# Tanh-gated cross-attention followed by a quantized gated feed-forward block

A Trainium2 kernel in Tile, and a series of changes to it. Each change is traced through the code, then its result is given.

The kernel handles 4096 tokens of width 512 as 32 tiles of 128 partitions: attention against a short context first, then a gate, up and down feed-forward with block-quantized weights and integer activations. TensorE forms the products in PSUM; the gate, up and most down products use a seven-product block scheme whose partial sums ScalarE copies from PSUM and VectorE adds. Large SBUF tiles share the 20 slots of tag `s8` in pool `big`, while the first residual, the raw gate and up values and the gate integers pass through DRAM tiles. Semaphores and slots follow from the recorded reads and writes of each tile, and tiles of one tag take their slots in code order. The gate and up stage stands under `tc.manual_schedule(engines={mybir.EngineType.PE})`, and a few instructions elsewhere are pinned with `tc.keep_in_program_order`.

## The inputs

The reference program's inputs, by name, type and shape:

~~~text
x: float32 [4, 1024, 512]
ctx_1024: float32 [4, 64, 512]
g_xattn: float32 [1]
g_ffn: float32 [1]
L0_xattn_w_q: float32 [512, 1024]
L0_xattn_w_k: float32 [512, 1024]
L0_xattn_w_v: float32 [512, 1024]
L0_xattn_w_o: float32 [1024, 512]
L0_ffn_w_gate: float32 [1536, 512]
L0_ffn_w_up: float32 [1536, 512]
L0_ffn_w_down: float32 [512, 1536]
~~~

## The kernel

This version passes the check below. Parts that the changes do not touch are left out, as marked.

~~~python
from contextlib import ExitStack
import concourse.bass as bass
import concourse.tile as tile
from concourse import bass_isa, mybir
from concourse._compat import with_exitstack
F32 = mybir.dt.float32
I16 = mybir.dt.int16
I32 = mybir.dt.int32
U16 = mybir.dt.uint16
AF = mybir.ActivationFunctionType
ALU = mybir.AluOpType
AX = mybir.AxisListType
PSUM = bass.MemoryType.PSUM
DRAM = bass.MemoryType.DRAM
P = 128
EPS = 1e-5
MAGIC = 12582912.0
ACT_QMAX = 32767.0
W_QMAX = 7.0
@with_exitstack
def kernel_body(
    ctx: ExitStack,
# ... lines 23 to 35 left out
):
    nc = tc.nc
    B, S, H = x.shape
    KL = ctx_in.shape[1]
    D = 64
    INNER = w_q.shape[1]
    NH = INNER // D
    I = w_gate.shape[0]
    T = B * S
    NT = T // P
    TPB = S // P
    HC = H // P
    HP = NH // 2
    IC = I // P
    TB = 512
    NTB = T // TB
    UI = 2
    UPB = IC // UI
    NU = NTB * UPB
    UW = UI * TB
    CT = B * KL
    QB = 32
    NQB = H // QB
    GRP = 4
    NG = NT // GRP
    NJ = TB // P
    HH = H // 2
    NS = 20
    RAW = 4
    NV = NU // 2
    RW = 32
    BL = 32
    UPE = 4
    xf = x.flatten_outer_dims()
    of = out.flatten_outer_dims()
    const = ctx.enter_context(tc.tile_pool(name="const", bufs=1))
    dram = ctx.enter_context(tc.tile_pool(name="dram", bufs=1, space=DRAM))
    big = ctx.enter_context(tc.tile_pool(name="big", bufs=NS))
    def slot(shape, name, dtype=F32):
        return big.tile(shape, dtype, name=name, tag="s8")
    ident = const.tile([P, P], F32, name="ident")
    cmask = const.tile([P, KL], F32, name="cmask")
    nc.gpsimd.memset(cmask, 0.0)
    nc.gpsimd.affine_select(
        out=cmask, in_=cmask, compare_op=ALU.is_ge, fill=-10000.0, base=0,
        pattern=[[-1, KL]], channel_multiplier=1,
    )
    am_x = const.tile([P, NT], F32, name="am_x")
    am_gate = const.tile([P, NU], F32, name="am_gate")
    am_up = const.tile([P, NU + 2], F32, name="am_up")
    am_gs = const.tile([P, NU], F32, name="am_gs")
    am_p = const.tile([P, NU + 2], F32, name="am_p")
    am_o = const.tile([P, NU + 2], F32, name="am_o")
    top_gate = const.tile([P, 4 * NV], F32, name="top_gate")
    count = [const.tile([P, NU + 2], F32, name=f"count{k}") for k in range(2)]
    mv1 = const.tile([P, NT, 2], F32, name="mv1")
    mv2 = const.tile([P, NT, 2], F32, name="mv2")
    rstd1 = const.tile([P, NT], F32, name="rstd1")
    rstd2 = const.tile([P, NT], F32, name="rstd2")
    x1_d = [dram.tile([P, H], F32, name=f"x1_d{t}") for t in range(NT)]
    xq_d = [dram.tile([P, HC, TB], F32, name=f"xq_d{tb}") for tb in range(NTB)]
    ts_d = [dram.tile([P, 4, HC // 2, TB], F32, name=f"ts_d{tp}") for tp in range(NTB // 2)]
    gate_d = [dram.tile([P, UW], F32, name=f"gate_d{u}") for u in range(NU)]
    up_d = dram.tile([NU, P, UW], F32, name="up_d")
    gsi_d = dram.tile([NU, P, UW], I16, name="gsi_d")
    def rstd_of(pool, parts, tag):
        n = sum(dst.shape[1] for dst, _ in parts)
        ve = pool.tile([P, n], F32, name=f"ve_{tag}", tag="ve")
        at = 0
        for dst, var in parts:
            nc.vector.tensor_scalar(ve[:, at : at + dst.shape[1]], var, EPS, None, ALU.add)
            at += dst.shape[1]
        s = pool.tile([P, n], F32, name=f"s_{tag}", tag="vs")
        nc.scalar.activation(s, ve, AF.Sqrt)
        r = pool.tile([P, n], F32, name=f"r_{tag}", tag="vr")
        nc.vector.reciprocal(r, s)
        nc.vector.tensor_tensor(r, ve, r, ALU.mult)
        nc.vector.tensor_tensor(s, s, r, ALU.add)
        nc.vector.tensor_scalar(s, s, 0.5, None, ALU.mult)
        at = 0
        for dst, _ in parts:
            nc.vector.reciprocal(dst, s[:, at : at + dst.shape[1]])
            at += dst.shape[1]
    def over_all(parts, name):
        m = const.tile([P, len(parts)], F32, name=f"m_{name}")
        for k, am in enumerate(parts):
            nc.vector.tensor_reduce(m[:, k : k + 1], am, AX.X, ALU.max)
        a = const.tile([P, len(parts)], F32, name=f"a_{name}")
        nc.gpsimd.partition_all_reduce(a, m, P, bass_isa.ReduceOp.max)
        return a
    def act_scale(a, unit, name):
        s = const.tile([P, 1], F32, name=f"sc_{name}")
        if unit is not None:
            v = const.tile([P, 1], F32, name=f"v_{name}")
            nc.vector.tensor_scalar(v, a, unit, None, ALU.mult)
            a = v
        nc.vector.tensor_scalar(s, a, 1.0 / ACT_QMAX, 1e-12, ALU.mult, ALU.max)
        inv = const.tile([P, 1], F32, name=f"inv_{name}")
        nc.vector.reciprocal(inv, s)
        if unit is not None:
            nc.vector.tensor_scalar(inv, inv, unit, None, ALU.mult)
        return s, inv
    def dequantized(pool, src, w, name, in_order=False):
        nc.sync.dma_start(out=w, in_=src)
        wb = w.rearrange("p (n k) -> p n k", k=QB)
        am = pool.tile([P, NQB], F32, name=f"wam_{name}", tag="wam")
        ins = nc.vector.tensor_reduce(am, wb, AX.X, ALU.max, apply_absolute_value=True)
        if in_order:
            tc.keep_in_program_order(ins)
        nc.vector.tensor_scalar(am, am, 1.0 / W_QMAX, 1e-12, ALU.mult, ALU.max)
        inv = pool.tile([P, NQB], F32, name=f"winv_{name}", tag="winv")
        nc.vector.reciprocal(inv, am)
        shape = [P, NQB, QB]
        nc.vector.tensor_tensor(wb, wb, inv.unsqueeze(2).to_broadcast(shape), ALU.mult)
        nc.vector.tensor_scalar(w, w, MAGIC, MAGIC, ALU.add, ALU.subtract)
        nc.vector.tensor_tensor(wb, wb, am.unsqueeze(2).to_broadcast(shape), ALU.mult)
    def turned(ps, w, dst):
        for j in range(4):
            nc.tensor.transpose(ps[:, j, :], w[:, j * P : (j + 1) * P], ident)
        nc.scalar.copy(dst, ps)
    def weight_chunk(pool, psp, src, dst, name, in_order):
        w = pool.tile([P, H], F32, name=f"w_{name}", tag="wraw")
        dequantized(pool, src, w, name, in_order)
        turned(psp.tile([P, 4, P], F32, name=f"wps_{name}", tag="tr"), w, dst)
    wgT, wuT, wd, wdT, up_chunks = [], [], [], [], []
    def gate_chunk(pool, psp, oc):
        if oc % 4 == 0:
            wgT.append(slot([P, HC, 4 * P], f"wgT{oc // 4}"))
        cols = slice((oc % 4) * P, (oc % 4 + 1) * P)
        weight_chunk(
            pool, psp, w_gate[oc * P : (oc + 1) * P, :], wgT[-1][:, :, cols], f"g{oc}", oc < 2
        )
    def up_chunk(psp, w):
        oc = len(up_chunks)
        up_chunks.append(oc)
        if oc % 4 == 0:
            wuT.append(slot([P, HC, 4 * P], f"wuT{oc // 4}"))
        cols = slice((oc % 4) * P, (oc % 4 + 1) * P)
        turned(psp.tile([P, 4, P], F32, name=f"wps_u{oc}", tag="tr"), w, wuT[-1][:, :, cols])
    def down_chunk(pool, k):
        if k % 4 == 0:
            wd.append(slot([P, 4, H], f"wd{k // 4}"))
        cc, rc = divmod(k, H // P)
        dequantized(
            pool, w_down[rc * P : (rc + 1) * P, cc * H : (cc + 1) * H], wd[cc][:, rc, :], f"d{k}"
        )
    def down_turned(psp):
        for cc in range(IC // 4):
            wdT.append(slot([P, 4, H], f"wdT{cc}"))
            for rc in range(H // P):
                turned(
                    psp.tile([P, 4, P], F32, name=f"wps_d{cc}_{rc}", tag="tr"), wd[cc][:, rc, :],
                    wdT[cc][:, :, rc * P : (rc + 1) * P],
                )
                yield
    LO, HI = slice(0, HC // 2), slice(HC // 2, HC)
    add, sub = ALU.add, ALU.subtract
    def weight_sums(wT, into, p, name):
        if p % 2 == 0:
            into.append(slot([P, 2, 3, HC // 2, P], f"s{name}{p // 2}"))
        w = wT[p // 2]
        c0 = slice((p % 2) * 2 * P, (p % 2) * 2 * P + P)
        c1 = slice((p % 2) * 2 * P + P, (p % 2 + 1) * 2 * P)
        a11, a12, a21, a22 = w[:, LO, c0], w[:, HI, c0], w[:, LO, c1], w[:, HI, c1]
        s1, s2, s4 = (into[-1][:, p % 2, k] for k in range(3))
        nc.vector.tensor_tensor(s1, a21, a22, add)
        nc.vector.tensor_tensor(s2, s1, a11, sub)
        nc.vector.tensor_tensor(a21, a11, a21, sub)
        nc.vector.tensor_tensor(s4, a12, s2, sub)
        return {1: a11, 2: a12, 3: s4, 4: a22, 5: s1, 6: s2, 7: a21}
    xg = {}
    def load_group(g):
        xg[g] = slot([P, GRP, H], f"xg{g}")
        nc.sync.dma_start(
            out=xg[g],
            in_=xf[g * GRP * P : (g + 1) * GRP * P].rearrange("(i p) h -> p i h", p=P),
        )
    def stats(pool, src, dst, tag, in_order=False):
        st = pool.tile([P, 6], F32, name=f"st_{tag}", tag="st")
        ins = nc.vector.bn_stats(st, src)
        if in_order:
            tc.keep_in_program_order(ins)
        nc.vector.bn_aggr(dst, st)
    def group_stats(pool, g, in_order=False):
        for i in range(GRP):
            stats(pool, xg[g][:, i, :], mv1[:, g * GRP + i, :], f"a{g}_{i}", in_order)
    def of_group(g):
        return slice(g * GRP, (g + 1) * GRP)
    m_all, vwo = [], []
    tanh_g = []
    pools = ctx.enter_context(ExitStack())
    pa = pools.enter_context(tc.tile_pool(name="pa", bufs=2))
    ps_tr = pools.enter_context(tc.tile_pool(name="ps_tr", bufs=3, space=PSUM))
    def normed(t):
        g, i = divmod(t, GRP)
        xn = pa.tile([P, H], F32, name=f"xn{t}", tag="xn")
        nc.vector.tensor_scalar(
            xn, xg[g][:, i, :], mv1[:, t, 0:1], rstd1[:, t : t + 1], ALU.subtract, ALU.mult
        )
        ps = ps_tr.tile([P, 4, P], F32, name=f"ps_xn{t}", tag="tr")
        for hc in range(HC):
            nc.tensor.transpose(ps[:, hc, :], xn[:, hc * P : (hc + 1) * P], ident)
        xnT = pa.tile([P, HC, P], F32, name=f"xnT{t}", tag="xnT")
        nc.scalar.copy(xnT, ps)
        return xnT
    with tc.tile_pool(name="su", bufs=1) as su, tc.tile_pool(
        name="ps_mm", bufs=5, space=PSUM
    ) as ps_mm:
        cols, rows = (su.tile([P, BL], F32, name=f"{n}_no") for n in ("col", "row"))
        nc.vector.memset(rows, 1.0)
        nc.vector.tensor_tensor_scan(cols, rows, rows, 0.0, ALU.mult, ALU.add)
        nc.vector.transpose(rows, cols)
        nc.vector.memset(ident, 0.0)
        for k in range(P // BL):
            w = slice(k * BL, (k + 1) * BL)
            nc.vector.tensor_tensor(ident[w, w], cols[w], rows[w], ALU.is_equal)
        for k, (first, step) in enumerate(((1, 1), (NU * P, -1))):
            ci = su.tile([P, NU], I32, name=f"ci{k}", tag="ci")
            nc.gpsimd.iota(ci, pattern=[[step * P, NU]], base=first, channel_multiplier=step)
            nc.gpsimd.tensor_copy(count[k][:, :NU], ci)
        c_sb = slot([P, CT // P, H], "c_sb")
        nc.sync.dma_start(
            out=c_sb, in_=ctx_in.flatten_outer_dims().rearrange("(g p) h -> p g h", p=P)
        )
        def load_weight(w, name):
            parts = []
            v = w.rearrange("(c p) n -> p c n", p=P)
            n = v.shape[1] // 2
            for k in range(2):
                parts.append(slot([P, n, v.shape[2]], f"{name}{k}"))
                nc.sync.dma_start(out=parts[-1], in_=v[:, k * n : (k + 1) * n, :])
            return parts
        wk = load_weight(w_k, "wk_sb")
        wq = load_weight(w_q, "wq_sb")
        for i, g in enumerate((g_xattn, g_ffn)):
            g1 = const.tile([1, 1], F32, name=f"g1_{i}")
            nc.sync.dma_start(out=g1, in_=g.unsqueeze(0))
            gb = const.tile([P, 1], F32, name=f"gb_{i}")
            nc.gpsimd.partition_broadcast(gb, g1)
            tg = const.tile([P, 1], F32, name=f"tg_{i}")
            nc.scalar.activation(tg, gb, AF.Tanh)
# ... lines 277 to 281 left out
        for g in range(CT // P):
            ps = ps_tr.tile([P, 4, P], F32, name=f"ps_c{g}", tag="tr")
# ... lines 284 to 286 left out
        def of_ctx(w, q, name):
            ps = ps_mm.tile([P, 2, CT], F32, name=f"ps_{name}{q}", tag="mm")
            for i in range(2):
                cols = slice((2 * q + i) * P, (2 * q + i + 1) * P)
                for hc in range(HC):
                    nc.tensor.matmul(
                        ps[:, i, :], w[hc // 2][:, hc % 2, cols], ctxT[:, hc, :],
                        start=(hc == 0), stop=(hc == HC - 1),
                    )
            return ps
        kT = slot([P, HP, CT], "kT")
        for q in range(HP // 2):
# ... lines 299 to 304 left out
        def query_turned(hp):
            ps = ps_tr.tile([P, 4, P], F32, name=f"ps_wq{hp}", tag="tr")
            for hc in range(HC):
                tc.keep_in_program_order(
                    nc.tensor.transpose(
                        ps[:, hc, :], wq[hc // 2][:, hc % 2, hp * P : (hp + 1) * P], ident
                    )
                )
            nc.vector.tensor_copy(wqT[hp // 4][:, hp % 4, :], ps.rearrange("p c n -> p (c n)"))
        query_turned(0)
        xnT = {}
        for hp in range(HP):
            if hp + 1 < HP:
                query_turned(hp + 1)
            else:
                for t in range(2):
                    xnT[t] = normed(t)
            for h2 in range(HC // 2):
                two = [
                    ps_mm.tile([P, 2, CT], F32, name=f"ps_m{hp}_{h2}_{j}", tag="mm")
                    for j in range(2)
                ]
                for i in range(2):
                    hc = 2 * h2 + i
                    for j in range(2):
                        half = slice(j * D, (j + 1) * D)
                        nc.tensor.matmul(
                            two[j][:, i, :],
                            wqT[hp // 4][half, hp % 4, hc * P : (hc + 1) * P], kT[half, hp, :],
                            start=True, stop=True,
                        )
                for j in range(2):
                    for b in range(B):
                        at = (hp % 4) * P + (j if b % 2 == 0 else 1 - j) * D
                        dst = m_all[b][hp // 4][:, 2 * h2 : 2 * h2 + 2, at : at + D]
                        src = two[j][:, :, b * KL : (b + 1) * KL]
                        if j == 0:
                            nc.scalar.copy(dst, src)
                        else:
                            nc.vector.tensor_copy(dst, src)
            if hp % 2 == 1:
                ps = of_ctx(wv, hp // 2, "v")
# ... lines 347 to 352 left out
        for a in range(B // 2):
            for hp in range(HP):
                for b in (2 * a, 2 * a + 1):
                    ps = ps_mm.tile([P, H], F32, name=f"ps_vo{b}_{hp}", tag="mm")
# ... lines 357 to 370 left out
    with tc.tile_pool(name="ps_s", bufs=2, space=PSUM) as ps_s, tc.tile_pool(
        name="ps_o", bufs=1, space=PSUM
    ) as ps_o:
        def scores(t, xnT):
            sc = ps_s.tile([P, INNER], F32, name=f"sc{t}", tag="sc")
            for n in range(INNER // 512):
                for hc in range(HC):
                    nc.tensor.matmul(
                        sc[:, n * 512 : (n + 1) * 512], xnT[:, hc, :],
                        m_all[t // TPB][n][:, hc, :], start=(hc == 0), stop=(hc == HC - 1),
                    )
            return sc
        def attend(t, sc):
            b = t // TPB
            g, i = divmod(t, GRP)
            e = pa.tile([P, NH, KL], F32, name=f"e{t}", tag="e")
# ... lines 387 to 392 left out
            mx = pa.tile([P, NH], F32, name=f"mx{t}", tag="mx")
# ... lines 394 to 398 left out
            sm = pa.tile([P, NH], F32, name=f"sm{t}", tag="sm")
            nc.vector.tensor_reduce(sm, e, AX.X, ALU.add)
            rs = pa.tile([P, NH], F32, name=f"rs{t}", tag="rs")
# ... lines 402 to 406 left out
            eT = pa.tile([P, HP, P], F32, name=f"eT{t}", tag="eT")
            for q in range(HP // 4):
                ps = ps_tr.tile([P, 4, P], F32, name=f"ps_e{t}_{q}", tag="tr")
# ... lines 410 to 413 left out
            po = ps_o.tile([P, H], F32, name=f"po{t}", tag="po")
# ... lines 415 to 423 left out
        def renormed(t):
# ... lines 425 to 427 left out
            xn = pa.tile([P, H], F32, name=f"xm{t}", tag="xm")
# ... lines 429 to 434 left out
            ps = ps_tr.tile([P, 4, P], F32, name=f"ps_xm{t}", tag="tr")
# ... lines 436 to 441 left out
        for t in range(NT):
# ... lines 443 to 472 left out
            if t >= last:
                oc = t - last
                w = pa.tile([P, H], F32, name=f"w_eu{oc}", tag="wup", bufs=UPE)
# ... lines 476 to 481 left out
    with tc.tile_pool(name="praw", bufs=RAW) as praw, tc.tile_pool(
        name="ps_g", bufs=2, space=PSUM
    ) as ps_g, tc.manual_schedule(engines={mybir.EngineType.PE}):
        raw_of = {}
        def unit_steps(v, a, b, name, sums, done):
            bank = {
                k: ps_g.tile([P, TB], F32, name=f"{k}{name}{v}", tag=k) for k in ("pp", "pq", "pn")
            }
            r0, r1 = (
                praw.tile([P, UI, TB], F32, name=f"raw_{name}{v}_{k}", tag="raw") for k in range(2)
            )
            raw_of[name] = (r0, r1)
            def prod(k, at, start):
                for h in range(HC // 2):
                    nc.tensor.matmul(
                        bank[at], a[k][:, h, :], b[k][:, h, :],
                        start=start and h == 0, stop=h == HC // 2 - 1, skip_group_check=True,
                    )
            def m1():
                prod(1, "pp", True)
                nc.scalar.copy(r0[:, 1, :], bank["pp"])
            def m5():
                prod(5, "pn", True)
            def m2():
                prod(2, "pp", False)
                nc.scalar.copy(r0[:, 0, :], bank["pp"])
            def m6():
                prod(6, "pq", True)
                nc.vector.tensor_tensor(r1[:, 0, :], bank["pq"], r0[:, 1, :], add)
            def m7():
                prod(7, "pq", False)
                nc.vector.tensor_tensor(r1[:, 1, :], bank["pq"], r0[:, 1, :], add)
                sums(r1[:, 1, :], bank["pn"], v, 1)
            def m4():
                prod(4, "pq", False)
                sums(r0[:, 1, :], bank["pq"], v, 2)
                done(r0, v, 0)
            def m3():
                prod(3, "pn", False)
                sums(r1[:, 0, :], bank["pn"], v, 3)
                done(r1, v, 1)
            return [m1, m5, m2, m6, m7, m4, m3]
        tail = []
        def interleaved(steps):
            m1, m5, m2, m6, *rest = steps
            for k, step in enumerate((m1, m5, m2, m6)):
                step()
                if k < len(tail):
                    tail[k]()
            tail[:] = rest
        def unit_of(v, k):
            tp, p = divmod(v, UPB)
            return (2 * tp + k) * UPB + p
        au, su_t = [], []
        with tc.tile_pool(name="pb", bufs=2) as pb, tc.tile_pool(
            name="ps_tr2", bufs=2, space=PSUM
        ) as ps_tr:
            def on_dve(tb, h):
                v = xT[tb][:, h, :]
                nc.vector.tensor_scalar(v, v, inv_x, MAGIC, ALU.mult, ALU.add)
                nc.vector.tensor_scalar(v, v, MAGIC, None, ALU.subtract)
            def on_act(tb, h):
                v = xT[tb][:, h, :]
                q = pb.tile([P, TB], I16, name=f"xi{tb}_{h}", tag="xi")
                nc.scalar.activation(q, v, AF.Copy, scale=inv_x)
                nc.scalar.copy(v, q)
            def token_side(tp):
                x0, x1 = xT[2 * tp], xT[2 * tp + 1]
                if tp + 1 < NTB // 2:
                    t = [
                        pb.tile([P, HC // 2, TB], F32, name=f"t{k}_{tp}", tag="t", bufs=5)
# ... lines 553 to 579 left out
            def gate_sum(r, ps, v, k):
                c = 4 * v + k
                nc.vector.tensor_tensor_reduce(
                    r, ps, r, 1.0, -3.0e38, ALU.add, ALU.max, top_gate[:, c : c + 1]
                )
            def gate_done(r, v, k):
                u = unit_of(v, k)
                rf = r.rearrange("p i n -> p (i n)")
                if k == 0:
                    nc.vector.tensor_reduce(
                        top_gate[:, 4 * v : 4 * v + 1], r[:, 0, :], AX.X, ALU.max
                    )
                nc.vector.tensor_reduce(
                    am_gate[:, u : u + 1], rf, AX.X, ALU.max, apply_absolute_value=True
                )
                nc.scalar.dma_start(out=gate_d[u], in_=rf)
            ready = []
            for v in range(NV):
# ... lines 598 to 600 left out
                if v < IC - UPE:
                    oc = UPE + v
                    w = pb.tile([P, H], F32, name=f"w_u{oc}", tag="wraw")
# ... lines 604 to 611 left out
        def sixteen(si, sg):
            nc.vector.tensor_scalar(si, sg, 65536.0, 65535.0, ALU.mult, ALU.min)
        with tc.tile_pool(name="pc", bufs=2) as pc, tc.tile_pool(
            name="ps_tr3", bufs=2, space=PSUM
        ) as ps_tr:
# ... lines 617 to 629 left out
            def load_gates(v):
                gt = slot([P, 2, UW], f"gt{v}")
                for k in range(2):
                    nc.sync.dma_start(out=gt[:, k, :], in_=gate_d[unit_of(v, k)])
                return gt
            def up_sum(r, ps, v, k):
                nc.vector.tensor_tensor(r, ps, r, add)
            raw = {}
            def up_done(r, v, k):
                u = unit_of(v, k)
                raw[u] = r.rearrange("p i n -> p (i n)")
                if v != order[-1]:
                    nc.vector.tensor_reduce(
                        am_up[:, u : u + 1], raw[u], AX.X, ALU.max, apply_absolute_value=True
                    )
                nc.scalar.dma_start(out=up_d[u], in_=raw[u])
            gsi = {}
            def gate_integers(v, gt, c_gs):
                for k in range(2):
                    u = unit_of(v, k)
                    g = gt[:, k, :]
                    gi = pc.tile([P, UW], I16, name=f"gi{u}", tag="gi")
                    nc.scalar.activation(gi, g, AF.Copy, scale=inv_g)
                    nc.scalar.activation(g, gi, AF.Sigmoid, scale=s_g)
                    si = pc.tile([P, UW], U16, name=f"si{u}", tag="si")
                    nc.scalar.activation(si, g, AF.Copy, scale=65536.0)
                    gsi[u] = pc.tile([P, UW], I16, name=f"q{u}", tag="q", bufs=5)
                    nc.vector.scalar_tensor_tensor(gsi[u], gi, c_gs, si, ALU.mult, ALU.mult)
                    nc.sync.dma_start(out=gsi_d[u], in_=gsi[u])
            def half_of_last(k, c):
                u, r = unit_of(order[-1], k), raw_of["up"][k][:, c, :]
                at = u if c == 1 - k else NU + k
                nc.vector.tensor_reduce(
                    am_up[:, at : at + 1], r, AX.X, ALU.max, apply_absolute_value=True
                )
                ar = pc.tile([P, TB], F32, name=f"arh{k}_{c}", tag="ar")
                nc.scalar.activation(ar, r, AF.Abs)
                nc.vector.tensor_tensor_reduce(
                    ar, ar, gsi[u][:, c * TB : (c + 1) * TB], 1.0, 0.0, ALU.mult, ALU.max,
                    am_p[:, at : at + 1],
                )
            def product_of(v, k):
                u = unit_of(v, k)
                ar = pc.tile([P, UW], F32, name=f"ar{u}", tag="ar")
                nc.scalar.activation(ar, raw[u], AF.Abs)
                nc.vector.tensor_tensor_reduce(
                    ar, ar, gsi.pop(u), 1.0, 0.0, ALU.mult, ALU.max, am_p[:, u : u + 1]
                )
            def products(v):
                for k in range(2):
                    product_of(v, k)
            def gate_pass():
                for u in range(NU):
                    g = pc.tile([P, UW], F32, name=f"gt_all{u}", tag="ar")
                    nc.sync.dma_start(out=g, in_=gate_d[u])
                    gi = pc.tile([P, UW], I16, name=f"gi_all{u}", tag="gi")
                    nc.scalar.activation(gi, g, AF.Copy, scale=inv_g)
                    nc.scalar.activation(g, gi, AF.Sigmoid, scale=s_g)
                    si = pc.tile([P, UW], U16, name=f"si_all{u}", tag="si")
# ... lines 689 to 702 left out
            for at, v in enumerate(order):
# ... lines 704 to 710 left out
                if at == 0:
                    tops = over_all([am_gate, top_gate], "gate")
                    s_g, inv_g = act_scale(tops[:, 0:1], s_x, "gate")
                    unit_gs = const.tile([P, 1], F32, name="unit_gs")
                    nc.vector.tensor_scalar(unit_gs, s_g, 1.0 / 65536.0, None, ALU.mult)
                    gv = const.tile([P, 1], I16, name="gv")
                    nc.vector.tensor_scalar(gv, tops[:, 1:2], inv_g, None, ALU.mult)
                    gs1 = const.tile([P, 1], F32, name="gs1")
                    nc.scalar.activation(gs1, gv, AF.Sigmoid, scale=s_g)
                    gsi1 = const.tile([P, 1], U16, name="gsi1")
                    sixteen(gsi1, gs1)
                    top_gs = const.tile([P, 1], F32, name="top_gs")
                    nc.vector.tensor_tensor(top_gs, gv, gsi1, ALU.mult)
                    lim = const.tile([P, 1], F32, name="lim")
                    nc.vector.tensor_scalar(lim, s_g, ACT_QMAX * 1e-3, 0.3, ALU.mult, ALU.add)
                    real = const.tile([P, 1], F32, name="real")
                    nc.vector.tensor_tensor(real, top_gs, unit_gs, ALU.mult)
                    low = const.tile([P, 1], I32, name="low")
                    nc.vector.tensor_tensor(low, real, lim, ALU.is_lt)
                if at == 1:
                    branch = nc.values_load(low[0:1, 0:1], min_val=0, max_val=1)
                    with tc.If(branch > 0):
                        gate_pass()
                    s_gs, c_gs = act_scale(top_gs, unit_gs, "gs")
                    for k in order[:2]:
                        gate_integers(k, gates.pop(k), c_gs)
# ... lines 737 to 741 left out
            half_of_last(0, 0)
            for step, half in zip(tail, ((1, 1), (0, 1), (1, 0))):
                step()
                half_of_last(*half)
                for _ in range(4):
                    next(turn)
            early = []
            for k in range(UPB // 2):
                up, gs = slot([P, 2, UW], f"upe{k}"), slot([P, 2, UW], f"gse{k}", I16)
                for dst, src in ((up, up_d), (gs, gsi_d)):
                    nc.sync.dma_start(
                        out=dst, in_=src[2 * k : 2 * k + 2].rearrange("u p w -> p u w")
                    )
                early.append((up, gs))
    pe = ctx.enter_context(tc.tile_pool(name="pe", bufs=3))
    ps_d = ctx.enter_context(tc.tile_pool(name="ps_d", bufs=8, space=PSUM))
    def load_pair(k):
        up = slot([P, 2, UW], f"upe{k}")
        nc.sync.dma_start(out=up, in_=up_d[2 * k : 2 * k + 2].rearrange("u p w -> p u w"))
        gs = pe.tile([P, 2, UW], I16, name=f"gse{k}", tag="gse", bufs=4)
        nc.sync.dma_start(out=gs, in_=gsi_d[2 * k : 2 * k + 2].rearrange("u p w -> p u w"))
        return up, gs
    tops = over_all([am_up, am_p], "up")
    s_u, inv_u = act_scale(tops[:, 0:1], s_x, "up")
    least = const.tile([P, 1], F32, name="least")
    nc.vector.reciprocal(least, inv_u)
    nc.vector.tensor_scalar(least, least, -34000.0, None, ALU.mult)
    nc.vector.tensor_tensor(least, least, tops[:, 1:2], add)
    ends = [const.tile([P, NU + 2], F32, name=f"ends{k}") for k in range(2)]
    for k in range(2):
        nc.vector.scalar_tensor_tensor(ends[k], am_p, least, count[k], ALU.is_ge, ALU.mult)
    ends = over_all(ends, "ends")
    pick = const.tile([P, 1], I32, name="pick")
    nc.vector.tensor_scalar(pick, ends[:, 0:1], 1.0, 0.0, ALU.subtract, ALU.max)
    at = nc.values_load(pick[0:1, 0:1], min_val=0, max_val=NU * P - 1)
    up1 = pe.tile([RW, UW // RW], F32, name="up1", bufs=1)
    gs1 = pe.tile([RW, UW // RW], I16, name="gs1", bufs=1)
    for dst, src in ((up1, up_d), (gs1, gsi_d)):
        row = src.rearrange("u p w -> (u p) w")[bass.ds(at, 1)]
        nc.sync.dma_start(out=dst, in_=row.rearrange("o (a b) -> (o a) b", a=RW))
    many = const.tile([P, 1], F32, name="many")
    nc.vector.tensor_tensor(many, ends[:, 0:1], ends[:, 1:2], add)
    nc.vector.tensor_scalar(many, many, float(NU * P + 1), None, ALU.not_equal)
    below = const.tile([P, 1], F32, name="below")
    nc.vector.reciprocal(below, s_gs)
    nc.vector.tensor_tensor(below, below, lim, ALU.mult)
    nc.vector.scalar_tensor_tensor(below, below, 1.0, tops[:, 0:1], add, ALU.mult)
    nc.vector.tensor_tensor(below, below, least, ALU.is_ge)
    full = const.tile([P, 1], I32, name="full")
    nc.vector.tensor_tensor(full, many, below, ALU.max)
    nc.vector.memset(am_o, 0.0)
    a1 = pe.tile([RW, UW // RW], I16, name="a1", bufs=1)
    nc.vector.tensor_scalar(a1, up1, inv_u[:RW], None, ALU.mult)
    p1 = pe.tile([RW, UW // RW], F32, name="p1", bufs=1)
    for k in range(2):
        nc.vector.tensor_tensor_reduce(
            p1, a1, gs1, 1.0 - 2 * k, 0.0, ALU.mult, ALU.max, am_o[:RW, NU + k : NU + k + 1]
        )
    up_all, gs_all = slot([P, UW], "up_all"), slot([P, 2, UW], "gs_all", I16)
    branch = nc.values_load(full[0:1, 0:1], min_val=0, max_val=1)
    with tc.If(branch > 0):
        for u in range(NU):
            nc.sync.dma_start(out=up_all, in_=up_d[u])
            gs, a = gs_all[:, 0, :], gs_all[:, 1, :]
            nc.sync.dma_start(out=gs, in_=gsi_d[u])
            nc.vector.scalar_tensor_tensor(gs, gs, -1.0, gs, ALU.mult, ALU.max)
            nc.scalar.activation(a, up_all, AF.Abs, scale=inv_u)
            nc.vector.tensor_tensor_reduce(
                a, a, gs, 1.0, 0.0, ALU.mult, ALU.max, am_o[:, u : u + 1]
            )
    unit_o = const.tile([P, 1], F32, name="unit_o")
    nc.vector.tensor_tensor(unit_o, s_u, s_gs, ALU.mult)
    s_o, c_o = act_scale(over_all([am_o], "o"), unit_o, "o")
    k_y = const.tile([P, 1], F32, name="k_y")
    nc.vector.tensor_tensor(k_y, tanh_g[1], s_o, ALU.mult)
    def integers(k, up, gs, parts=1):
        o = slot([P, 2, UW], f"o{k}")
        for i in range(2):
            ui = pe.tile([P, UW], I16, name=f"uie{k}_{i}", tag="uie")
            nc.scalar.activation(ui, up[:, i, :], AF.Copy, scale=inv_u)
            n = UW // parts
            for c in range(parts):
                w = slice(c * n, (c + 1) * n)
                nc.vector.scalar_tensor_tensor(
                    o[:, i, w], ui[:, w], c_o, gs[:, i, w], ALU.mult, ALU.mult
                )
                nc.vector.tensor_scalar(
                    o[:, i, w], o[:, i, w], MAGIC, MAGIC, ALU.add, ALU.subtract
                )
        return o
    def sums(k, o):
        v = o.rearrange("p i (f a t n) -> p i f a t n", f=UI, t=2, n=P)
        a11, a21, a12, a22 = (v[:, :, f, :, t, :] for f in range(2) for t in range(2))
        ss = slot([P, 3, 2, 2, P], f"so{k}")
        s1, s2, s4 = (ss[:, j] for j in range(3))
        nc.vector.tensor_tensor(s1, a21, a22, add)
        nc.vector.tensor_tensor(s2, s1, a11, sub)
        nc.vector.tensor_tensor(a21, a11, a21, sub)
        nc.vector.tensor_tensor(s4, a12, s2, sub)
        return {1: a11, 2: a12, 3: s4, 4: a22, 5: s1, 6: s2, 7: a21}
    def down_sums(k):
        w = wdT[k].rearrange("p (c e) (n h) -> p c e n h", e=2, n=2)
        b11, b12, b21, b22 = (w[:, :, e, n, :] for e in range(2) for n in range(2))
        ts = slot([P, 4, 2, HH], f"tw{k}")
        t1, t2, t3, t4 = (ts[:, j] for j in range(4))
        nc.vector.tensor_tensor(t1, b12, b11, sub)
        nc.vector.tensor_tensor(t2, b22, t1, sub)
        nc.vector.tensor_tensor(t3, b22, b12, sub)
        nc.vector.tensor_tensor(t4, b21, t2, sub)
        return {1: b11, 2: b21, 3: b22, 4: t4, 5: t1, 6: t2, 7: t3}
    x1_of = {}
    def load_x1(t):
        x1_of[t] = pe.tile([P, H], F32, name=f"x1e{t}", tag="x1", bufs=6)
        tc.keep_in_program_order(nc.gpsimd.dma_start(out=x1_of[t], in_=x1_d[t]))
    def finish(t, c):
        x1 = x1_of.pop(t)
        nc.vector.scalar_tensor_tensor(x1, c, k_y, x1, ALU.mult, ALU.add)
        queue = nc.sync if t >= NT - 2 * NJ else nc.gpsimd
        queue.dma_start(out=of[t * P : (t + 1) * P, :], in_=x1)
    def pair_steps(q, a):
        bank = {
            k: ps_d.tile([P, HH], F32, name=f"{k}{q}", tag="d") for k in ("ep", "eq", "en")
        }
        c0, c1 = (pe.tile([P, 2, HH], F32, name=f"c{q}_{k}", tag="c", bufs=4) for k in range(2))
        def prod(k, at, start):
            for u in range(UPB):
                nc.tensor.matmul(
                    bank[at], a[u // 2][k][:, u % 2, q % 2, :], w_of[u // 2][k][:, u % 2, :],
                    start=start and u == 0, stop=u == UPB - 1, skip_group_check=True,
                )
        def m1():
            prod(1, "ep", True)
            nc.scalar.copy(c1[:, 0, :], bank["ep"])
        def m5():
            prod(5, "en", True)
        def m2():
            prod(2, "ep", False)
            nc.scalar.copy(c0[:, 0, :], bank["ep"])
        def m6():
            prod(6, "eq", True)
            nc.vector.tensor_tensor(c0[:, 1, :], bank["eq"], c1[:, 0, :], add)
        def m7():
            prod(7, "eq", False)
            nc.vector.tensor_tensor(c1[:, 1, :], bank["eq"], c1[:, 0, :], add)
            nc.vector.tensor_tensor(c1[:, 1, :], bank["en"], c1[:, 1, :], add)
        def m4():
            prod(4, "eq", False)
            nc.vector.tensor_tensor(c1[:, 0, :], bank["eq"], c1[:, 0, :], add)
            finish(2 * q + 1, c1.rearrange("p n h -> p (n h)"))
        def m3():
            prod(3, "en", False)
            nc.vector.tensor_tensor(c0[:, 1, :], bank["en"], c0[:, 1, :], add)
            finish(2 * q, c0.rearrange("p n h -> p (n h)"))
        return [m1, m5, m2, m6, m7, m4, m3]
    ps = [ps_d.tile([P, H], F32, name=f"ps_d{j}", tag="d") for j in range(NJ)]
    for j in range(NJ):
        load_x1(j)
    w_of = []
    for h in range(UPB // 2):
        o = integers(h, *early[h], 2 if h == 0 else 1)
        w_of.append(down_sums(h))
        for i in range(2):
            for f in range(UI):
                ic = (2 * h + i) * UI + f
                for j in range(NJ):
                    c0 = f * TB + j * P
                    nc.tensor.matmul(
                        ps[j], o[:, i, c0 : c0 + P], wdT[ic // 4][:, ic % 4, :],
                        start=(ic == 0), stop=(ic == IC - 1),
                    )
# ... lines 912 to 914 left out
    for tb in range(1, NTB):
# ... lines 916 to 919 left out
        for q in (2 * tb, 2 * tb + 1):
            load_x1(2 * q)
            load_x1(2 * q + 1)
            m1, m5, m2, m6, *rest = pair_steps(q, a)
            for k, step in enumerate((m1, m5, m2, m6)):
                step()
                if k < len(tail):
                    tail[k]()
            tail = rest
    for step in tail:
        step()
_INS = [
    "x", "ctx_1024", "g_xattn", "g_ffn", "L0_xattn_w_q", "L0_xattn_w_k", "L0_xattn_w_v",
    "L0_xattn_w_o", "L0_ffn_w_gate", "L0_ffn_w_up", "L0_ffn_w_down",
]
_OUTS = [((4, 1024, 512), "float32")]
def kernel(**inputs):
# ... lines 937 to 940 left out
    from concourse.bass_utils import run_bass_kernel_spmd as _run
    nc = _bacc.Bacc("TRN2", target_bir_lowering=False, num_devices=1)
    arrays, args = {}, []
    for name in _INS:
        a = _np.ascontiguousarray(inputs[name])
        arrays[f"in_{name}_dram"] = a
        args.append(nc.dram_tensor(f"in_{name}_dram", a.shape, _mybir.dt.from_np(a.dtype), kind="ExternalInput").ap())
    for i, (shape, dtype) in enumerate(_OUTS):
        dt = _mybir.dt.from_np(_np.dtype(dtype))
        args.append(nc.dram_tensor(f"out_{i}_dram", shape, dt, kind="ExternalOutput").ap())
# ... lines 951 to 953 left out
    got = tuple(r.results[0][f"out_{i}_dram"] for i in range(len(_OUTS)))
    return got[0]
~~~

## The check

Each version is built for the chip and then run in the instruction-level simulator with its race detector on. The run must end, and the outputs must be finite and agree with the reference within bounds. A version can fail by a data race (a PSUM bank conflict among them), a semaphore race, a deadlock, NaN or inf, wrong values, a read of memory that it has not written, or a refusal by the build. The simulator fills memory that was never written with NaN and refuses most reads of bytes that still belong to an earlier tile. Tile gives a tile its slot at its first write; tiles of one tag take their slots in the order in which the code first writes them, while other ready work may be reordered; a deadlock over slots is found when the kernel is built.

## Change 1, to the kernel above

~~~diff
--- before.py
+++ after.py
@@ -135,13 +135,11 @@
         if unit is not None:
             nc.vector.tensor_scalar(inv, inv, unit, None, ALU.mult)
         return s, inv
-    def dequantized(pool, src, w, name, in_order=False):
+    def dequantized(pool, src, w, name):
         nc.sync.dma_start(out=w, in_=src)
         wb = w.rearrange("p (n k) -> p n k", k=QB)
         am = pool.tile([P, NQB], F32, name=f"wam_{name}", tag="wam")
-        ins = nc.vector.tensor_reduce(am, wb, AX.X, ALU.max, apply_absolute_value=True)
-        if in_order:
-            tc.keep_in_program_order(ins)
+        nc.vector.tensor_reduce(am, wb, AX.X, ALU.max, apply_absolute_value=True)
         nc.vector.tensor_scalar(am, am, 1.0 / W_QMAX, 1e-12, ALU.mult, ALU.max)
         inv = pool.tile([P, NQB], F32, name=f"winv_{name}", tag="winv")
         nc.vector.reciprocal(inv, am)
@@ -153,18 +151,16 @@
         for j in range(4):
             nc.tensor.transpose(ps[:, j, :], w[:, j * P : (j + 1) * P], ident)
         nc.scalar.copy(dst, ps)
-    def weight_chunk(pool, psp, src, dst, name, in_order):
+    def weight_chunk(pool, psp, src, dst, name):
         w = pool.tile([P, H], F32, name=f"w_{name}", tag="wraw")
-        dequantized(pool, src, w, name, in_order)
+        dequantized(pool, src, w, name)
         turned(psp.tile([P, 4, P], F32, name=f"wps_{name}", tag="tr"), w, dst)
     wgT, wuT, wd, wdT, up_chunks = [], [], [], [], []
     def gate_chunk(pool, psp, oc):
         if oc % 4 == 0:
             wgT.append(slot([P, HC, 4 * P], f"wgT{oc // 4}"))
         cols = slice((oc % 4) * P, (oc % 4 + 1) * P)
-        weight_chunk(
-            pool, psp, w_gate[oc * P : (oc + 1) * P, :], wgT[-1][:, :, cols], f"g{oc}", oc < 2
-        )
+        weight_chunk(pool, psp, w_gate[oc * P : (oc + 1) * P, :], wgT[-1][:, :, cols], f"g{oc}")
     def up_chunk(psp, w):
         oc = len(up_chunks)
         up_chunks.append(oc)
@@ -249,10 +245,6 @@
         for k in range(P // BL):
             w = slice(k * BL, (k + 1) * BL)
             nc.vector.tensor_tensor(ident[w, w], cols[w], rows[w], ALU.is_equal)
-        for k, (first, step) in enumerate(((1, 1), (NU * P, -1))):
-            ci = su.tile([P, NU], I32, name=f"ci{k}", tag="ci")
-            nc.gpsimd.iota(ci, pattern=[[step * P, NU]], base=first, channel_multiplier=step)
-            nc.gpsimd.tensor_copy(count[k][:, :NU], ci)
         c_sb = slot([P, CT // P, H], "c_sb")
         nc.sync.dma_start(
             out=c_sb, in_=ctx_in.flatten_outer_dims().rearrange("(g p) h -> p g h", p=P)
~~~

The change drops the `in_order` pin from the first two gate chunks' `tensor_reduce`, and removes the loop that fills `count[k][:, :NU]` through `ci` with `iota` and `tensor_copy`. Two things are to be checked: whether the unpinned gate chunks still get their `wam` and `s8` slots without a circular wait, and whether every column of `count[k]` read in computing `ends` is written beforehand.

In `dequantized` the reduce takes `wb` from its own DMA and writes `am`. The readers of `am` are the `tensor_scalar`, the reciprocal and the last `tensor_tensor` of the same call, so a `wam` slot comes back without any later chunk. Slots of `wam` and `s8` are granted in code order with or without the pin. Removing the pin deletes an ordering condition and adds none, so this place holds.

Each `count[k]` is a `const` tile of `[P, NU + 2]`, and allocating it writes nothing. Its columns 0 to `NU` - 1 were written by `nc.gpsimd.tensor_copy(count[k][:, :NU], ci)`, which the diff deletes together with the `iota` behind it. Later `nc.vector.scalar_tensor_tensor(ends[k], am_p, least, count[k], ALU.is_ge, ALU.mult)` takes the whole tile, k = 0 first, all `NU + 2` columns.

With that writer gone no printed line fills these columns before the read, and `count0` is read where it was never written. On a chip, stale bytes would reach `pick` and `many` through `ends`.

Verdict: it reads memory that it has not written, or goes out of bounds.

Result: the version read memory that it had not written, or went out of bounds.

~~~text
RuntimeError: Attempt to read data for sbuf tensor count0_76 (id: 15) accessed memory that's uninitialized
~~~

## Change 2, to the kernel above

~~~diff
--- before.py
+++ after.py
@@ -135,13 +135,11 @@
         if unit is not None:
             nc.vector.tensor_scalar(inv, inv, unit, None, ALU.mult)
         return s, inv
-    def dequantized(pool, src, w, name, in_order=False):
+    def dequantized(pool, src, w, name):
         nc.sync.dma_start(out=w, in_=src)
         wb = w.rearrange("p (n k) -> p n k", k=QB)
         am = pool.tile([P, NQB], F32, name=f"wam_{name}", tag="wam")
-        ins = nc.vector.tensor_reduce(am, wb, AX.X, ALU.max, apply_absolute_value=True)
-        if in_order:
-            tc.keep_in_program_order(ins)
+        nc.vector.tensor_reduce(am, wb, AX.X, ALU.max, apply_absolute_value=True)
         nc.vector.tensor_scalar(am, am, 1.0 / W_QMAX, 1e-12, ALU.mult, ALU.max)
         inv = pool.tile([P, NQB], F32, name=f"winv_{name}", tag="winv")
         nc.vector.reciprocal(inv, am)
@@ -153,18 +151,16 @@
         for j in range(4):
             nc.tensor.transpose(ps[:, j, :], w[:, j * P : (j + 1) * P], ident)
         nc.scalar.copy(dst, ps)
-    def weight_chunk(pool, psp, src, dst, name, in_order):
+    def weight_chunk(pool, psp, src, dst, name):
         w = pool.tile([P, H], F32, name=f"w_{name}", tag="wraw")
-        dequantized(pool, src, w, name, in_order)
+        dequantized(pool, src, w, name)
         turned(psp.tile([P, 4, P], F32, name=f"wps_{name}", tag="tr"), w, dst)
     wgT, wuT, wd, wdT, up_chunks = [], [], [], [], []
     def gate_chunk(pool, psp, oc):
         if oc % 4 == 0:
             wgT.append(slot([P, HC, 4 * P], f"wgT{oc // 4}"))
         cols = slice((oc % 4) * P, (oc % 4 + 1) * P)
-        weight_chunk(
-            pool, psp, w_gate[oc * P : (oc + 1) * P, :], wgT[-1][:, :, cols], f"g{oc}", oc < 2
-        )
+        weight_chunk(pool, psp, w_gate[oc * P : (oc + 1) * P, :], wgT[-1][:, :, cols], f"g{oc}")
     def up_chunk(psp, w):
         oc = len(up_chunks)
         up_chunks.append(oc)
~~~

The change removes the `in_order` parameter from `dequantized` and `weight_chunk`, so the `tensor_reduce` of the first two gate chunks is no longer kept in program order. Two things are to be checked: whether every call of `dequantized` and `weight_chunk` matches the shorter signature, and whether tiles of tags `wam`, `wraw` and `s8` get slots without a circular wait wherever the scheduler places that reduce.

`weight_chunk(pool, psp, src, dst, name)` takes five arguments, and `gate_chunk` passes `pool`, `psp`, rows of `w_gate`, columns of `wgT[-1]` and `f"g{oc}"`. `dequantized(pool, src, w, name)` takes four. `weight_chunk` passes exactly those, and `down_chunk` passes `pool`, a block of `w_down`, `wd[cc][:, rc, :]` and `f"d{k}"`. The printed calls bind as the bodies need.

The reduce reads `wb`, filled by the `nc.sync.dma_start`, and writes `am`. Its other users, up to the last `tensor_tensor`, need only that call's `w`, `am` and `inv`, so a `wam` slot returns without a later chunk. A `wraw` slot returns after the four transposes in `turned`, and `wgT` takes its `s8` slot at `nc.scalar.copy(dst, ps)`.

The pin was an ordering condition on top of these. Slots of a tag are granted in code order either way, so dropping it removes a condition and adds none: whatever could start with the pin can start without it. The data waits on `wb` and `am` remain.

Verdict: it passes the check.

Result: the version passed the check.

## Change 3, to the kernel above

~~~diff
--- before.py
+++ after.py
@@ -822,9 +822,11 @@
             n = UW // parts
             for c in range(parts):
                 w = slice(c * n, (c + 1) * n)
-                nc.vector.scalar_tensor_tensor(
+                ins = nc.vector.scalar_tensor_tensor(
                     o[:, i, w], ui[:, w], c_o, gs[:, i, w], ALU.mult, ALU.mult
                 )
+                if parts > 1:
+                    tc.keep_in_program_order(ins)
                 nc.vector.tensor_scalar(
                     o[:, i, w], o[:, i, w], MAGIC, MAGIC, ALU.add, ALU.subtract
                 )
@@ -853,14 +855,19 @@
     def load_x1(t):
         x1_of[t] = pe.tile([P, H], F32, name=f"x1e{t}", tag="x1", bufs=6)
         tc.keep_in_program_order(nc.gpsimd.dma_start(out=x1_of[t], in_=x1_d[t]))
+    def on_top(t, c, h=slice(0, H)):
+        x1 = x1_of[t][:, h]
+        nc.vector.scalar_tensor_tensor(x1, c, k_y, x1, ALU.mult, ALU.add)
     def finish(t, c):
+        on_top(t, c)
         x1 = x1_of.pop(t)
-        nc.vector.scalar_tensor_tensor(x1, c, k_y, x1, ALU.mult, ALU.add)
         queue = nc.sync if t >= NT - 2 * NJ else nc.gpsimd
         queue.dma_start(out=of[t * P : (t + 1) * P, :], in_=x1)
     def pair_steps(q, a):
+        last = 2 * q + 2 == NT
         bank = {
-            k: ps_d.tile([P, HH], F32, name=f"{k}{q}", tag="d") for k in ("ep", "eq", "en")
+            k: ps_d.tile([P, HH], F32, name=f"{k}{q}", tag="d")
+            for k in ("ep", "eq", "en", *(("e7", "e4") if last else ()))
         }
         c0, c1 = (pe.tile([P, 2, HH], F32, name=f"c{q}_{k}", tag="c", bufs=4) for k in range(2))
         def prod(k, at, start):
@@ -892,6 +899,27 @@
             prod(3, "en", False)
             nc.vector.tensor_tensor(c0[:, 1, :], bank["en"], c0[:, 1, :], add)
             finish(2 * q, c0.rearrange("p n h -> p (n h)"))
+        LEFT, RIGHT = slice(0, HH), slice(HH, H)
+        def out_half(h):
+            nc.sync.dma_start(
+                out=of[(2 * q + 1) * P : (2 * q + 2) * P, h], in_=x1_of[2 * q + 1][:, h]
+            )
+        def m5_last():
+            m5()
+            nc.scalar.copy(c1[:, 1, :], bank["en"])
+        def m7_last():
+            prod(7, "e7", True)
+            nc.vector.tensor_tensor(c1[:, 0, :], bank["e7"], c0[:, 1, :], add)
+            nc.vector.tensor_tensor(c1[:, 1, :], c1[:, 1, :], c1[:, 0, :], add)
+            on_top(2 * q + 1, c1[:, 1, :], RIGHT)
+            out_half(RIGHT)
+            on_top(2 * q + 1, c1[:, 0, :], LEFT)
+        def m4_last():
+            prod(4, "e4", True)
+            on_top(2 * q + 1, bank["e4"], LEFT)
+            out_half(LEFT)
+        if last:
+            return [m1, m5_last, m2, m6, m7_last, m3, m4_last]
         return [m1, m5, m2, m6, m7, m4, m3]
     ps = [ps_d.tile([P, H], F32, name=f"ps_d{j}", tag="d") for j in range(NJ)]
     for j in range(NJ):
~~~

The change pins the split `scalar_tensor_tensor` in `integers`, and gives the last pair separate banks `e7` and `e4`, a new step order and half-row stores. Two things are to be checked: whether the last pair's five `ps_d` banks get slots beside those the preceding pair holds, and whether `m7_last`, `m3` and `m4_last` find in `c0`, `c1` and `en` exactly the products each output half needs.

`ps_d` has `bufs=8`, and a `[P, HH]` tile, 256 fp32 values, is padded to one bank. With `NT` = 32, `2 * q + 2 == NT` holds only for q = 15, which takes five banks; pair 14 holds three, eight in all. Pair 14's `m7`, `m4` and `m3` stand between pair 15's first four steps and need neither `e7` nor `e4`.

Call the products P1 to P7. `m1` leaves P1 in `c1[:, 0, :]`, `m5_last` P5 in `c1[:, 1, :]`, `m6` P1+P6 in `c0[:, 1, :]`. `m7_last` forms P1+P6+P7, adds P5 for the right half and puts P1+P6+P7, without P5, on the left half; `m4_last` adds P4 there, as `m4` does. `m3` comes after that read of `c0[:, 1, :]`. By the Trainium skill's PSUM page a first matmul clears only its own bank's bits, so `en` accumulates to P5+P3.

The pin is called before the `tensor_scalar` is traced, and `ui`, `c_o` and `gs` are written above it, so its data comes only from earlier code, and `o` takes its `s8` slot at that write in the same order as without the pin.

Verdict: it passes the check.

Result: the version passed the check.
